# A change to a kernel

A Trainium2 kernel in Tile. Each change is traced through the code before it is run; then its result is given, and at the end why.

## The inputs

From the reference program:

~~~python
kernel_name = 'mk_gps_d4_gnn_r8_c858e6'
~~~

The reference program's inputs, by name, type and shape:

~~~text
x: float32 [1250, 512]
src: int32 [21250]
dst: int32 [21250]
edge_attr_2: float32 [21250, 2]
edge_weight: float32 [21250]
L0_gnn_Wl: float32 [3, 512, 512]
L0_gnn_bl: float32 [3, 512]
L0_gnn_Wr: float32 [3, 512, 512]
L0_gnn_br: float32 [3, 512]
L0_gnn_We: float32 [3, 2, 512]
L0_gnn_att: float32 [3, 512]
L0_gnn_b_out: float32 [3, 512]
L0_gnn_gamma: float32 [3, 512]
L0_gnn_beta: float32 [3, 512]
L0_mix_W_qkv: float32 [512, 1536]
L0_mix_W_out: float32 [512, 512]
L0_mix_b_out: float32 [512]
L0_ffn_gate_w: float32 [1, 512, 8]
L0_ffn_experts: float32 [8, 512, 512]
L1_gnn_W1: float32 [512, 1024]
L1_gnn_att_src1: float32 [4, 256]
L1_gnn_att_dst1: float32 [4, 256]
L1_gnn_b1: float32 [1024]
L1_gnn_W2: float32 [1024, 1024]
L1_gnn_att_src2: float32 [4, 256]
L1_gnn_att_dst2: float32 [4, 256]
L1_gnn_b2: float32 [1024]
L1_gnn_fcW: float32 [1024, 512]
L1_gnn_fcb: float32 [512]
L1_mix_Wq: float32 [512, 512]
L1_mix_Wk: float32 [512, 512]
L1_mix_Wv: float32 [512, 512]
L1_mix_W1: float32 [512, 512]
L1_mix_W2: float32 [512, 512]
L1_ffn_gate_w: float32 [8, 512]
L1_ffn_gate_b: float32 [8]
L1_ffn_sw1: float32 [2, 256, 512]
L1_ffn_sb1: float32 [2, 256]
L1_ffn_sw2: float32 [2, 512, 256]
L1_ffn_sb2: float32 [2, 512]
L1_ffn_rw1: float32 [8, 256, 512]
L1_ffn_rb1: float32 [8, 256]
L1_ffn_rw2: float32 [8, 512, 256]
L1_ffn_rb2: float32 [8, 512]
L2_gnn_W_bases: float32 [512, 256]
L2_gnn_W_comb: float32 [512, 32]
L2_gnn_b_comb: float32 [32]
L2_gnn_conv_bias: float32 [512]
L2_gnn_W_res: float32 [512, 512]
L2_gnn_b_res: float32 [512]
L2_gnn_gamma: float32 [512]
L2_gnn_beta: float32 [512]
L2_mix_W_qkv: float32 [1536, 512]
L2_mix_W_out: float32 [512, 512]
L2_mix_b_out: float32 [512]
L2_ffn_rc_w1: float32 [512, 512, 3]
L2_ffn_rc_b1: float32 [512]
L2_ffn_rc_w2: float32 [10, 512, 3]
L2_ffn_rc_b2: float32 [10]
L2_ffn_sh_w1: float32 [256, 512, 9]
L2_ffn_sh_b1: float32 [256]
L2_ffn_sh_w2: float32 [512, 256, 1]
L2_ffn_sh_b2: float32 [512]
L2_ffn_e_w1: float32 [10, 512, 256]
L2_ffn_e_b1: float32 [10, 256]
L2_ffn_e_w2: float32 [10, 256, 512]
L2_ffn_e_b2: float32 [10, 512]
L2_ffn_ln_g: float32 [512]
L2_ffn_ln_b: float32 [512]
L3_gnn_W: float32 [512, 512]
L3_gnn_b: float32 [512]
L3_mix_w_qkv: float32 [1536, 512]
L3_mix_w_out: float32 [512, 512]
L3_mix_b_out: float32 [512]
L3_ffn_Wg: float32 [512, 32]
L3_ffn_W1: float32 [32, 512, 512]
L3_ffn_b1: float32 [32, 512]
L3_ffn_W2: float32 [32, 512, 512]
L3_ffn_b2: float32 [32, 512]
~~~

## The kernel

This version passes the check below. Parts that the changes do not touch are left out, as marked.

~~~python
from contextlib import ExitStack
import numpy as np
import concourse.bacc as bacc
import concourse.bass as bass
import concourse.tile as tile
from concourse import mybir
from concourse.bass_utils import run_bass_kernel_spmd
F32 = mybir.dt.float32
BF16 = mybir.dt.bfloat16
F16 = mybir.dt.float16
I32 = mybir.dt.int32
U32 = mybir.dt.uint32
U16 = mybir.dt.uint16
# ... lines 14 to 17 left out
D = 512
NT = 10
NP = NT * 128
# ... lines 21 to 25 left out
BIG = 1.0e30
SLICES = ((0, 512), (512, 512), (1024, 256))
CSL = ((0, 417), (417, 417), (834, 416))
CAP = 98
def rows(t):
    return LAST if t == NT - 1 else 128
class Net:
    def __init__(self, ctx, tc, I):
        self.tc, self.nc, self.I = tc, tc.nc, I
        nc = self.nc
        self.const = ctx.enter_context(tc.tile_pool(name="const", bufs=1))
        self.dram = ctx.enter_context(
            tc.tile_pool(name="dram", bufs=1, space=bass.MemoryType.DRAM))
        self.wp = ctx.enter_context(tc.tile_pool(name="weights", bufs=4))
        self.bp = ctx.enter_context(tc.tile_pool(name="biases", bufs=5))
        self.ps = ctx.enter_context(
            tc.tile_pool(name="psum", bufs=4, space=bass.MemoryType.PSUM))
        self.sm = ctx.enter_context(tc.tile_pool(name="small", bufs=2))
# ... lines 44 to 61 left out
        nc.vector.tensor_scalar(self.tri, ji, pi, None, op0=ALU.is_gt)
# ... lines 63 to 69 left out
    def mm(self, shape=(128, 512), dt=F32):
        return self.ps.tile(list(shape), dt, tag="mm", name="mm")
    def tp(self, shape, dt=F32):
        return self.ps.tile(list(shape), dt, tag="tp", name="tp")
    def evac(self, out, psum):
        self._evac ^= 1
        if self._evac:
            self.nc.scalar.copy(out, psum)
        else:
            self.nc.vector.tensor_copy(out, psum)
    def weight(self, src, k, n):
        w = self.wp.tile([128, k, n], F32, tag="w", name="w")
        self.nc.sync.dma_start(w, src.rearrange("(k p) n -> p k n", p=128))
        return w
    def rowvec(self, src, n=D):
        b = self.bp.tile([128, n], F32, tag="b", name="b")
        self.nc.sync.dma_start(b, src.unsqueeze(0).to_broadcast([128, n]))
        return b
# ... lines 88 to 91 left out
    def transpose_tile(self, dst, src, n=4):
        p = self.tp([128, n, 128])
        for c in range(n):
            self.nc.tensor.transpose(p[:, c, :], src[:, c * 128:(c + 1) * 128], self.ident)
        self.evac(dst, p)
    def transpose_all(self, dst, src):
        for t in range(NT):
            self.transpose_tile(dst[:, :, t * 128:(t + 1) * 128], src[:, t, :])
    def nat(self, xT, w, t, k=4, n0=0, n=512):
        p = self.mm([128, n])
        for c in range(k):
            self.nc.tensor.matmul(p, lhsT=xT[:, c, t * 128:(t + 1) * 128],
                                  rhs=w[:, c, n0:n0 + n], start=c == 0, stop=c == k - 1)
        return p
    def feat(self, w, xT, f, s, n, k=4):
        p = self.mm([128, n])
        for c in range(k):
            self.nc.tensor.matmul(p, lhsT=w[:, c, f * 128:(f + 1) * 128],
                                  rhs=xT[:, c, s:s + n], start=c == 0, stop=c == k - 1)
        return p
    def add_to_x(self, t, src):
        r = rows(t)
        self.nc.vector.tensor_tensor(self.x[:r, t, :], self.x[:r, t, :], src[:r], op=ALU.add)
    def stats(self, src, n=NT, eps=1e-5):
# ... lines 116 to 124 left out
        nc.vector.reciprocal(rs, rs)
        return mv, rs
    def layernorm(self, xn, xnT=None):
        mv, rs = self.stats(self.x)
        for t in range(NT):
            self.nc.vector.tensor_scalar(xn[:, t, :], self.x[:, t, :], mv[:, t, 0:1],
                                         rs[:, t:t + 1], op0=ALU.subtract, op1=ALU.mult)
            if xnT is not None:
                self.transpose_tile(xnT[:, :, t * 128:(t + 1) * 128], xn[:, t, :])
# ... lines 134 to 144 left out
    def bcast_T(self, dst, col):
        p = self.tp([128, 128])
        self.nc.tensor.transpose(p, col.to_broadcast([128, 128]), self.ident)
        self.evac(dst, p)
    def sort_edges(self):
# ... lines 150 to 156 left out
        tab = self.dram.tile([128 * T, 8], F32, name="edge_table")
        rowtab = self.dram.tile([128 * EC, 1], I32, name="row_table")
        with self.tc.tile_pool(name="sort", bufs=1) as p:
# ... lines 160 to 207 left out
            nc.vector.tensor_tensor(start, end, nt, op=ALU.subtract)
# ... lines 209 to 261 left out
    def count_edges(self, NB):
        nc = self.nc
        self.ctab = self.dram.tile([NP, NP + 4], F32, name="ctab")
        with self.tc.tile_pool(name="count", bufs=3) as p, \
                self.tc.tile_pool(name="count1", bufs=1) as p1:
            wide = p1.tile([128, NP], F16, name="wide")
# ... lines 268 to 282 left out
            for t in range(T):
# ... lines 284 to 287 left out
                for s, n in SLICES:
                    m = self.mm([128, n])
# ... lines 290 to 296 left out
                nc.scalar.activation(NB[:, t, :], q, AF.Copy, bias=-BIG, scale=BIG)
# ... lines 298 to 308 left out
            cm = p1.tile([128, NT], F32, name="cm")
            nc.vector.tensor_scalar(cm, s4[:, :, 2], 1.0, None, op0=ALU.max)
            nc.vector.reciprocal(cm, cm)
            mean = p1.tile([128, NT, 2], F32, name="mean")
            nc.vector.tensor_tensor(mean, s4[:, :, 0:2],
                                    cm.unsqueeze(2).to_broadcast([128, NT, 2]), op=ALU.mult)
            mtab = self.dram.tile([128 * T, 2], F32, name="mtab")
            mrec = p1.tile([128, T, 2], F32, name="mrec")
# ... lines 317 to 321 left out
            mrec2 = p1.tile([128, T, 2], F32, name="mrec2")
            nc.sync.dma_start(mrec2, mtab.rearrange("(p t) r -> p t r", t=T))
            nc.vector.tensor_tensor(self.rec[:, :, 3:5], self.rec[:, :, 3:5], mrec2, op=ALU.add)
    def linear_attention(self, xT, w_qkv, w_out, b_out, qscale, finish):
        nc = self.nc
        def phi(out, psum, n, scale):
            m = tmp.tile([128, 512], F32, tag="m", name="m")
            r = tmp.tile([128, 512], F32, tag="r", name="r")
            if scale == 1.0:
                nc.vector.tensor_scalar(m[:, :n], psum, 0.0, None, op0=ALU.min)
            else:
                nc.vector.tensor_scalar(m[:, :n], psum, scale, 0.0, op0=ALU.mult, op1=ALU.min)
            nc.scalar.activation(r[:, :n], psum, AF.Relu, scale=scale)
            nc.scalar.activation(m[:, :n], m[:, :n], AF.Exp)
            nc.vector.tensor_tensor(out, m[:, :n], r[:, :n], op=ALU.add)
        with self.tc.tile_pool(name="la", bufs=1) as p, \
                self.tc.tile_pool(name="latmp", bufs=2) as tmp:
            wk = self.weight(w_qkv[:, D:2 * D], 4, D)
            wv = self.weight(w_qkv[:, 2 * D:3 * D], 4, D)
            wq = self.weight(w_qkv[:, 0:D], 4, D)
# ... lines 342 to 344 left out
            for t in range(NT):
                phi(k[:, t, :], self.nat(xT, wk, t), D, 1.0)
                self.evac(v[:, t, :], self.nat(xT, wv, t))
            for f in range(4):
                for s, n in SLICES:
                    phi(q[:, f, s:s + n], self.feat(wq, xT, f, s, n), n, qscale)
            wo = self.weight(w_out, 4, D)
            bo = self.rowvec(b_out)
            kv = p.tile([128, 4, 128], F32, name="kv")
            ks = p.tile([128, 4, 128], F32, name="ks")
            for f in range(4):
                fs = slice(f * 128, (f + 1) * 128)
                a = self.mm([128, 128])
# ... lines 358 to 361 left out
                b = self.mm([128, 128])
# ... lines 363 to 368 left out
            for f in range(4):
                for s, n in SLICES:
                    num = self.mm([128, n])
                    nc.tensor.matmul(num, lhsT=kv[:, f, :], rhs=q[:, f, s:s + n],
                                     start=True, stop=True)
                    dps = self.mm([128, n])
# ... lines 375 to 377 left out
                    finish(den[:, :n], dps)
                    nc.vector.reciprocal(den[:, :n], den[:, :n])
                    nc.vector.tensor_tensor(q[:, f, s:s + n], num, den[:, :n], op=ALU.mult)
            for t in range(NT):
                o = tmp.tile([128, D], F32, tag="r", name="o")
                nc.vector.tensor_tensor(o, self.nat(q, wo, t), bo, op=ALU.add)
                self.add_to_x(t, o)
    def gatv2(self, k, cur, curT, NB, last):
        nc, I = self.nc, self.I
        tl = self.dram.tile([NP, D], F32, name="xl%d" % k)
        tr = self.dram.tile([NP, D], F32, name="xr%d" % k)
        H = self.dram.tile([NP, D + 1], F32, name="h%d" % k)
        wl = self.weight(I["L0_gnn_Wl"][k], 4, D)
        bl = self.rowvec(I["L0_gnn_bl"][k])
        wr = self.weight(I["L0_gnn_Wr"][k], 4, D)
        br = self.rowvec(I["L0_gnn_br"][k])
        att = self.rowvec(I["L0_gnn_att"][k])
        reset = self.reset
        with self.tc.tile_pool(name="gat", bufs=3) as p:
            we = self.bp.tile([128, D], F32, tag="b", name="we")[:2, :]
            nc.sync.dma_start(we, I["L0_gnn_We"][k])
            for t in range(NT):
                for w, b, dst in ((wl, bl, tl), (wr, br, tr)):
                    o = p.tile([128, D], F32, tag="s", name="o")
                    nc.vector.tensor_tensor(o, self.nat(curT, w, t), b, op=ALU.add)
                    nc.scalar.dma_start(dst[t * 128:(t + 1) * 128, :], o)
            mprev = p.tile([128, 1], F32, tag="m", name="m")
            nc.vector.memset(mprev, -BIG)
# ... lines 406 to 419 left out
            def right(t):
                xl, xr, ea = st[t]
                m = self.mm()
# ... lines 423 to 425 left out
            def logits(t):
# ... lines 427 to 431 left out
                junk = p.tile([128, D], F32, tag="s", name="junk")
                nc.vector.scalar_tensor_tensor(junk, s, 1.0, att, op0=ALU.mult, op1=ALU.mult,
                                               accum_out=lg)
                st[t] = [xl, lg]
            def spread(t):
                xl, lg = st[t]
                lr = self.tp([128, 128])
                nc.tensor.transpose(lr, lg.to_broadcast([128, 128]), self.ident)
                st[t] = [xl, lr]
            def weights(t):
# ... lines 442 to 446 left out
                nc.vector.tensor_tensor_reduce(out=z, in0=lr, in1=NB[:, t, :], op0=ALU.add,
                                               op1=ALU.max, scale=1.0, scalar=m0, accum_out=m1)
                neg = p.tile([128, 1], F32, tag="neg", name="neg")
                nc.vector.tensor_scalar(neg, m1, -1.0, None, op0=ALU.mult)
                w = p.tile([128, 128], F32, tag="w", name="w")
                den = p.tile([128, 1], F32, tag="den", name="den", bufs=5)
                nc.scalar.activation(w, z, AF.Exp, bias=neg, accum_out=den)
                sc = p.tile([128, 1], F32, tag="sc", name="sc", bufs=5)
                nc.scalar.activation(sc, m0, AF.Exp, bias=neg)
# ... lines 456 to 464 left out
            def mix(t):
                xl, wT, den, sc = st[t]
                y = self.mm()
# ... lines 468 to 479 left out
            stages = ((mix, 7), (turn, 6), (spread, 5), (right, 3), (weights, 5), (logits, 4),
# ... lines 481 to 485 left out
        with self.tc.tile_pool(name="gato", bufs=2) as p:
            b = self.rowvec(I["L0_gnn_b_out"][k])
            ga = self.rowvec(I["L0_gnn_gamma"][k])
            be = self.rowvec(I["L0_gnn_beta"][k])
            for t in range(NT):
# ... lines 491 to 494 left out
                nc.vector.reciprocal(r, r)
# ... lines 496 to 499 left out
            for t in range(NT):
                if last:
                    self.add_to_x(t, cur[:, t, :])
                else:
                    self.transpose_tile(curT[:, :, t * 128:(t + 1) * 128], cur[:, t, :])
    def norm_relu(self, cur, gamma, beta):
        nc = self.nc
        mv, rs = self.stats(cur)
        for t in range(NT):
            c = cur[:, t, :]
            nc.vector.tensor_scalar(c, c, mv[:, t, 0:1], rs[:, t:t + 1],
                                    op0=ALU.subtract, op1=ALU.mult)
            nc.gpsimd.tensor_tensor(c, c, gamma, op=ALU.mult)
            nc.gpsimd.tensor_tensor(c, c, beta, op=ALU.add)
            nc.scalar.activation(c, c, AF.Relu)
    def layer0_attn(self):
        nc, I = self.nc, self.I
        with self.tc.tile_pool(name="l0", bufs=1) as p:
            xn = p.tile([128, NT, D], F32, name="xn")
            xnT = p.tile([128, 4, NP], F32, name="xnT")
            self.sort_edges()
            self.layernorm(xn, xnT)
            self.linear_attention(
                xnT, I["L0_mix_W_qkv"], I["L0_mix_W_out"], I["L0_mix_b_out"], 1.0,
                lambda o, d: nc.vector.tensor_scalar(o, d, 1e-6, None, op0=ALU.add))
            with self.tc.tile_pool(name="nb", bufs=1) as pb:
                NB = pb.tile([128, T, 128], BF16, name="NB")
                self.reset = pb.tile([128, T], F32, name="reset")
                nc.vector.tensor_scalar(self.reset, self.same, -1.0, 2.0 * BIG,
# ... lines 529 to 531 left out
                for k in range(3):
                    self.gatv2(k, xn, xnT, NB, k == 2)
# ... lines 534 to 540 left out
    def store_x(self, dst):
        nc = self.nc
        main = (NT - 1) * 128
        nc.sync.dma_start(dst[:main, :].rearrange("(t p) d -> p t d", p=128),
                          self.x[:, :NT - 1, :])
        nc.scalar.dma_start(dst[main:, :], self.x[:LAST, NT - 1, :])
    def layer0_ffn(self):
        nc, I = self.nc, self.I
        M = N // 8
        with self.tc.tile_pool(name="l0f", bufs=1) as p, \
                self.tc.tile_pool(name="l0ft", bufs=2) as tmp:
            xn = p.tile([128, NT, D], F32, name="xn")
            xnT = p.tile([128, 4, NP], F32, name="xnT")
            self.layernorm(xn, xnT)
# ... lines 555 to 558 left out
            for t in range(NT):
                r = rows(t)
                g = self.nat(xnT, gw, t, n=8)
                nc.vector.tensor_scalar(K[:r, t, :], g[:r], 1e-10, None, op0=ALU.max)
            for it in range(8):
# ... lines 564 to 568 left out
                nc.vector.reciprocal(cs, cs)
                nc.vector.tensor_tensor(K, K, cs.unsqueeze(1).to_broadcast([128, NT, 8]),
# ... lines 571 to 574 left out
                nc.vector.reciprocal(rs, rs)
                nc.vector.tensor_tensor(K, K, rs.unsqueeze(2).to_broadcast([128, NT, 8]),
                                        op=ALU.mult)
            KT = p.tile([8, NP], F32, name="KT")
            for t in range(NT):
                q = self.tp([8, 128])
                nc.tensor.transpose(q, K[:, t, :], self.ident)
                self.evac(KT[:, t * 128:(t + 1) * 128], q)
# ... lines 583 to 599 left out
            nc.vector.scalar_tensor_tensor(sel[:, 0, :N], KT[:, :N], 0.5, sel[:, 1, :N],
                                           op0=ALU.is_gt, op1=ALU.mult)
# ... lines 602 to 612 left out
            nc.vector.reciprocal(cnt, cnt)
            nc.vector.tensor_tensor(G, G, cnt.unsqueeze(2).to_broadcast([128, NT, 8]),
                                    op=ALU.mult)
            for e in range(8):
                w = self.weight(I["L0_ffn_experts"][e], 4, D)
                for t in range(NT):
                    self.add_scaled(t, self.nat(xnT, w, t), G[:, t, e:e + 1])
# ... lines 620 to 623 left out
    def global_attention(self, xn, xnT):
        nc, I = self.nc, self.I
        with self.tc.tile_pool(name="ga", bufs=3) as big, \
                self.tc.tile_pool(name="ga1", bufs=1) as p1, \
                self.tc.tile_pool(name="gatmp", bufs=3) as tmp:
            def large(shape):
                return big.tile(shape, F32, tag="big", name="big")
            wk = self.weight(I["L1_mix_WkT"], 4, D)
            kT = large([128, 4, NP])
            mx = p1.tile([128, 4], F32, name="mx")
            sm = p1.tile([128, 4], F32, name="sm")
            for f in range(4):
                for s, n in SLICES:
                    self.evac(kT[:, f, s:s + n], self.feat(wk, xnT, f, s, n))
                nc.vector.tensor_reduce(mx[:, f:f + 1], kT[:, f, :N], AX.X, ALU.max)
                nc.vector.tensor_scalar(mx[:, f:f + 1], mx[:, f:f + 1], -1.0, None, op0=ALU.mult)
                nc.scalar.activation(kT[:, f, :N], kT[:, f, :N], AF.Exp, bias=mx[:, f:f + 1],
                                     accum_out=sm[:, f:f + 1])
            nc.vector.reciprocal(sm, sm)
            ke = large([128, NT, D])
            for t in range(NT):
                q = self.tp([128, 4, 128])
                for f in range(4):
                    nc.tensor.transpose(q[:, f, :], kT[:, f, t * 128:(t + 1) * 128], self.ident)
                self.evac(ke[:, t, :].rearrange("p (f d) -> p f d", f=4), q)
            wv = self.weight(I["L1_mix_WvT"], 4, D)
            v = large([128, NT, D])
            for t in range(NT):
                self.evac(v[:, t, :], self.nat(xnT, wv, t))
            ctx = p1.tile([128, 4, D], F32, name="ctx")
            for f in range(4):
                c = self.mm()
                for t in range(NT):
                    r = rows(t)
                    nc.tensor.matmul(c, lhsT=ke[:r, t, f * 128:(f + 1) * 128], rhs=v[:r, t, :],
                                     start=t == 0, stop=t == NT - 1)
                nc.vector.tensor_scalar(ctx[:, f, :], c, sm[:, f:f + 1], None, op0=ALU.mult)
            wq = self.weight(I["L1_mix_WqT"], 4, D)
            qT = large([128, 4, NP])
            for t in range(NT):
                q = self.nat(xnT, wq, t)
                m = tmp.tile([128, 1], F32, tag="m", name="m")
                nc.vector.tensor_reduce(m, q, AX.X, ALU.max)
                nc.vector.tensor_scalar(m, m, -1.0, None, op0=ALU.mult)
                z = tmp.tile([128, 1], F32, tag="z", name="z")
                e = tmp.tile([128, D], F32, tag="e", name="e")
                nc.scalar.activation(e, q, AF.Exp, bias=m, accum_out=z)
                nc.vector.reciprocal(z, z)
                nc.vector.tensor_scalar(e, e, z, float(D) ** -0.5, op0=ALU.mult, op1=ALU.mult)
                self.transpose_tile(qT[:, :, t * 128:(t + 1) * 128], e)
            yT = large([128, 4, NP])
            for t in range(NT):
                a = self.nat(qT, ctx, t)
                nc.vector.tensor_tensor(xn[:, t, :], xn[:, t, :], a, op=ALU.add)
                self.transpose_tile(yT[:, :, t * 128:(t + 1) * 128], xn[:, t, :])
            w1 = self.weight(I["L1_mix_W1T"], 4, D)
            zT = large([128, 4, NP])
            for f in range(4):
                for s, n in SLICES:
                    self.evac(zT[:, f, s:s + n], self.feat(w1, yT, f, s, n))
            w2 = self.weight(I["L1_mix_W2T"], 4, D)
            for t in range(NT):
                r = rows(t)
                nc.gpsimd.tensor_tensor(self.x[:r, t, :], self.x[:r, t, :], xn[:r, t, :],
                                        op=ALU.add)
                self.add_to_x(t, self.nat(zT, w2, t))
    def attention_logits(self, xT, k, src, a_src, a_dst, a):
        nc, I = self.nc, self.I
        with self.tc.tile_pool(name="al", bufs=2) as p, \
                self.tc.tile_pool(name="al1", bufs=1) as p1:
            wa = p1.tile([128, k, 8], F32, name="wa")
            for h in range(4):
                w = self.weight(I[src][:, h * 256:(h + 1) * 256], k, 256)
                for i, name in enumerate((a_src, a_dst)):
                    att = self.rowvec(I[name][h], 256)
                    for c in range(k):
                        junk = p.tile([128, 256], F32, tag="junk", name="junk")
                        nc.vector.scalar_tensor_tensor(
                            junk, w[:, c, :], 1.0, att, op0=ALU.mult, op1=ALU.mult,
                            accum_out=wa[:, c, i * 4 + h:i * 4 + h + 1])
            for t in range(NT):
                self.evac(a[:, t, :], self.nat(xT, wa, t, k=k, n=8))
    def spread_rows(self, dst, cols):
        n = cols.shape[1]
        for i in range(0, n, 4):
            m = min(4, n - i)
            q = self.tp([128, m, 128])
            for j in range(m):
# ... lines 712 to 831 stand in the diff
        m8 = p.tile([128, 8], F32, tag="m8", name="m8")
        nc.vector.max(m8, v)
        i8 = p.tile([128, 8], U32, tag="i8", name="i8")
        nc.vector.max_index(i8, m8, v)
        f8 = p.tile([128, 8], F32, tag="f8", name="f8")
        nc.vector.tensor_copy(f8, i8)
        oh = []
        for j in range(2):
            o = p.tile([128, n], F32, tag="oh%d" % j, name="oh")
            nc.vector.tensor_scalar(o, self.iota[:, :n], f8[:, j:j + 1], None, op0=ALU.is_equal)
            oh.append(o)
        return m8, f8, oh
    def softmax(self, p, psum, n, bias=None):
        nc = self.nc
        e = p.tile([128, n], F32, tag="sme", name="sme")
        if bias is not None:
            nc.vector.tensor_tensor(e, psum, bias, op=ALU.add)
        else:
            nc.vector.tensor_copy(e, psum)
        m = p.tile([128, 1], F32, tag="smm", name="smm")
        nc.vector.tensor_reduce(m, e, AX.X, ALU.max)
        nc.vector.tensor_scalar(m, m, -1.0, None, op0=ALU.mult)
        z = p.tile([128, 1], F32, tag="smz", name="smz")
        nc.scalar.activation(e, e, AF.Exp, bias=m, accum_out=z)
        nc.vector.reciprocal(z, z)
        nc.vector.tensor_scalar(e, e, z, None, op0=ALU.mult)
        return e
    def layer1_ffn(self):
        nc, I = self.nc, self.I
        with self.tc.tile_pool(name="l1f", bufs=1) as p, \
                self.tc.tile_pool(name="l1ft", bufs=2) as tmp:
            xn = p.tile([128, NT, D], F32, name="xn")
            xnT = p.tile([128, 4, NP], F32, name="xnT")
            self.layernorm(xn, xnT)
            gw = p.tile([128, 4, 8], F32, name="gw")
            nc.sync.dma_start(gw, I["L1_ffn_gate_wT"].rearrange("(k p) n -> p k n", p=128))
            gb = self.rowvec(I["L1_ffn_gate_b"], 8)
            cw = p.tile([128, NT, 8], F32, name="cw")
            cwT = p.tile([10, NP], F32, name="cwT")
            nc.vector.memset(cwT, 1.0)
            b2 = p.tile([10, D], F32, name="b2")
            nc.sync.dma_start(b2[:8, :], I["L1_ffn_rb2"])
            nc.sync.dma_start(b2[8:10, :], I["L1_ffn_sb2"])
            for t in range(NT):
                pr = self.softmax(tmp, self.nat(xnT, gw, t, n=8), 8, gb)
                m8, f8, oh = self.top2(tmp, pr)
                nc.vector.tensor_scalar(cw[:, t, :], oh[0], m8[:, 0:1], None, op0=ALU.mult)
                nc.vector.scalar_tensor_tensor(cw[:, t, :], oh[1], m8[:, 1:2], cw[:, t, :],
                                               op0=ALU.mult, op1=ALU.add)
                q = self.tp([8, 128])
                nc.tensor.transpose(q, cw[:, t, :], self.ident)
                self.evac(cwT[:8, t * 128:(t + 1) * 128], q)
            def hidden(w1, b1):
                w = self.weight(w1, 4, 256)
                b = self.colvec(b1, 2)
                hT = tmp.tile([128, 2, NP], F32, tag="hT", name="hT", bufs=3)
                for f in range(2):
                    for s, n in SLICES:
                        nc.scalar.activation(hT[:, f, s:s + n], self.feat(w, xnT, f, s, n),
                                             AF.Gelu, bias=b[:, f:f + 1])
                return hT
            hs, ws = [], []
            for i in range(2):
                hs.append(hidden(I["L1_ffn_sw1T"][i], I["L1_ffn_sb1"][i]))
                ws.append(self.weight(I["L1_ffn_sw2T"][i], 2, D))
            for t in range(NT):
                ts = slice(t * 128, (t + 1) * 128)
                y = self.mm()
                for i in range(2):
                    for f in range(2):
                        nc.tensor.matmul(y, lhsT=hs[i][:, f, ts], rhs=ws[i][:, f, :],
                                         start=i + f == 0, stop=False)
                nc.tensor.matmul(y, lhsT=cwT[:, ts], rhs=b2, start=False, stop=True)
                self.add_to_x(t, y)
            for e in range(8):
                hT = hidden(I["L1_ffn_rw1T"][e], I["L1_ffn_rb1"][e])
                w = self.weight(I["L1_ffn_rw2T"][e], 2, D)
                for t in range(NT):
                    self.add_scaled(t, self.nat(hT, w, t, k=2), cw[:, t, e:e + 1])
    def layer2_attn(self):
        nc, I = self.nc, self.I
        with self.tc.tile_pool(name="l2", bufs=1) as p:
            xnT = p.tile([128, 4, NP], F32, name="xnT")
            with self.tc.tile_pool(name="l2n", bufs=1) as pn:
                xn = pn.tile([128, NT, D], F32, name="xn")
                self.layernorm(xn, xnT)
            self.linear_attention(
                xnT, I["L2_mix_W_qkvT"], I["L2_mix_W_outT"], I["L2_mix_b_out"], 1.0,
                lambda o, d: nc.vector.tensor_scalar(o, d, 1e-4, None, op0=ALU.max))
            with self.tc.tile_pool(name="egc", bufs=2) as tmp, \
                    self.tc.tile_pool(name="egc1", bufs=1) as p1:
                dinv = p1.tile([128, NT], F32, name="dinv")
# ... lines 924 to 926 left out
                nc.vector.reciprocal(dinv, dinv)
                wb = self.weight(I["L2_gnn_W_bases"], 4, 256)
                wc = self.weight(I["L2_gnn_W_comb"], 4, 32)
                wr = self.weight(I["L2_gnn_W_res"], 4, D)
                bc = self.rowvec(I["L2_gnn_b_comb"], 32)
                b1 = self.rowvec(I["L2_gnn_conv_bias"])
                b2 = self.rowvec(I["L2_gnn_b_res"])
                bases = p1.tile([128, NT, 256], F32, name="bases")
                comb = p1.tile([128, NT, 32], F32, name="comb")
                for t in range(NT):
                    nc.vector.tensor_scalar(bases[:, t, :], self.nat(xnT, wb, t, n=256),
                                            dinv[:, t:t + 1], None, op0=ALU.mult)
                    nc.vector.tensor_tensor(comb[:, t, :], self.nat(xnT, wc, t, n=32), bc,
                                            op=ALU.add)
                out = p1.tile([128, NT, D], F32, name="out")
                for t in range(NT):
                    o = out[:, t, :]
                    nc.vector.tensor_tensor(o, self.nat(xnT, wr, t), b1, op=ALU.add)
# ... lines 945 to 949 left out
                    y = self.mm([128, 256])
# ... lines 951 to 957 left out
                    for b in range(4):
                        m = tmp.tile([128, 8, 64], F32, tag="m", name="m")
                        nc.vector.tensor_tensor(
                            m, wt[:, :, b:b + 1].to_broadcast([128, 8, 64]),
                            ag[:, b:b + 1, :].to_broadcast([128, 8, 64]), op=ALU.mult)
                        nc.gpsimd.tensor_tensor(o, o, m.rearrange("p h f -> p (h f)"),
                                                op=ALU.add)
                self.norm_relu(out, self.rowvec(I["L2_gnn_gamma"]),
                               self.rowvec(I["L2_gnn_beta"]))
                for t in range(NT):
                    self.add_to_x(t, out[:, t, :])
    def layer2_ffn(self):
        nc, I = self.nc, self.I
        with self.tc.tile_pool(name="l2f", bufs=1) as p:
# ... lines 972 to 975 left out
            xT = xp[:, :, 4:4 + NP]
            self.layernorm(z, xT)
# ... lines 978 to 987 left out
            with self.tc.tile_pool(name="l2c", bufs=2) as cp, \
                    self.tc.tile_pool(name="l2c1", bufs=1) as cp1:
# ... lines 990 to 993 left out
                for f in range(4):
                    w = cp.tile([128, 12, 128], F32, tag="cw", name="cw")
                    nc.sync.dma_start(w, I["L2_ffn_rc_w1p"][f])
                    for s, n in CSL:
                        y = self.mm([128, n])
                        conv(y, w, xp, 3, 3, s, n)
                        nc.scalar.activation(rc[:, f, 1 + s:1 + s + n], y, AF.Gelu,
                                             bias=b1[:, f:f + 1])
# ... lines 1002 to 1004 left out
                nc.sync.dma_start(rb2, I["L2_ffn_rc_b2"].unsqueeze(1))
                for s, n in CSL:
                    y = self.mm([10, n])
# ... lines 1008 to 1010 left out
                for f in range(2):
                    w = cp.tile([128, 36, 128], F32, tag="cw", name="cw")
                    nc.sync.dma_start(w, I["L2_ffn_sh_w1p"][f])
                    for s, n in CSL:
                        y = self.mm([128, n])
                        conv(y, w, xp, 9, 0, s, n)
                        nc.scalar.activation(sh[:, f, s:s + n], y, AF.Silu, bias=sb1[:, f:f + 1])
# ... lines 1018 to 1022 left out
            nc.sync.dma_start(b2[10:11, :], I["L2_ffn_sh_b2"].unsqueeze(0))
            ws = self.weight(I["L2_ffn_sh_w2T"], 2, D)
            with self.tc.tile_pool(name="l2ft", bufs=2) as tmp:
                for t in range(NT):
# ... lines 1027 to 1032 left out
                    neg = tmp.tile([128, 1], F32, tag="neg", name="neg")
                    nc.vector.tensor_scalar(neg, m8[:, 0:1], -1.0, None, op0=ALU.mult)
                    ev = tmp.tile([128, 2], F32, tag="ev", name="ev")
                    tot = tmp.tile([128, 1], F32, tag="tot", name="tot")
                    nc.scalar.activation(ev, m8[:, 0:2], AF.Exp, bias=neg, accum_out=tot)
                    nc.vector.reciprocal(tot, tot)
# ... lines 1039 to 1045 left out
                    self.evac(gT[:10, ts], q)
                    y = self.mm()
# ... lines 1048 to 1052 left out
                for e in range(10):
                    w1 = self.weight(I["L2_ffn_e_w1"][e], 4, 256)
                    b1 = self.colvec(I["L2_ffn_e_b1"][e], 2)
                    w2 = self.weight(I["L2_ffn_e_w2"][e], 2, D)
                    hT = tmp.tile([128, 2, NP], F32, tag="hT", name="hT")
                    for f in range(2):
                        for s, n in SLICES:
                            y = self.feat(w1, xT, f, s, n)
# ... lines 1061 to 1064 left out
                            nc.scalar.activation(r[:, :n], y, AF.Relu, bias=b1[:, f:f + 1])
                            nc.scalar.activation(m[:, :n], m[:, :n], AF.Exp)
                            nc.vector.scalar_tensor_tensor(hT[:, f, s:s + n], m[:, :n], -1.0,
                                                           r[:, :n], op0=ALU.add, op1=ALU.add)
                    for t in range(NT):
                        nc.vector.scalar_tensor_tensor(z[:, t, :], self.nat(hT, w2, t, k=2),
                                                       gates[:, t, e:e + 1], z[:, t, :],
                                                       op0=ALU.mult, op1=ALU.add)
                ga = self.rowvec(I["L2_ffn_ln_g"])
                be = self.rowvec(I["L2_ffn_ln_b"])
                mv, rs = self.stats(z)
                for t in range(NT):
                    c = z[:, t, :]
                    nc.vector.tensor_scalar(c, c, mv[:, t, 0:1], rs[:, t:t + 1],
                                            op0=ALU.subtract, op1=ALU.mult)
                    nc.gpsimd.tensor_tensor(c, c, ga, op=ALU.mult)
                    nc.gpsimd.tensor_tensor(c, c, be, op=ALU.add)
                    self.add_to_x(t, c)
    def layer3_attn(self):
        nc, I = self.nc, self.I
        with self.tc.tile_pool(name="l3", bufs=1) as p:
            xnT = p.tile([128, 4, NP], F32, name="xnT")
            with self.tc.tile_pool(name="l3n", bufs=1) as pn:
                xn = pn.tile([128, NT, D], F32, name="xn")
                self.layernorm(xn, xnT)
            th = self.dram.tile([NP, D], F32, name="gcn_h")
            H = self.dram.tile([NP, D], F32, name="gcn_sum")
            with self.tc.tile_pool(name="gcn", bufs=3) as tmp:
                deg = self.s4[:, :, 3]
                pos = p.tile([128, NT], F32, name="pos")
                nc.vector.tensor_scalar(pos, deg, 0.0, None, op0=ALU.is_gt)
# ... lines 1096 to 1099 left out
                nc.vector.reciprocal(dinv, dinv)
                nc.vector.tensor_tensor(dinv, dinv, pos, op=ALU.mult)
                w = self.weight(I["L3_gnn_W"], 4, D)
                for t in range(NT):
                    o = tmp.tile([128, D], F32, tag="o", name="o")
                    nc.vector.tensor_scalar(o, self.nat(xnT, w, t), dinv[:, t:t + 1], None,
# ... lines 1106 to 1109 left out
                for t in range(T):
# ... lines 1111 to 1115 left out
                    y = self.mm()
# ... lines 1117 to 1122 left out
            self.linear_attention(
                xnT, I["L3_mix_w_qkvT"], I["L3_mix_w_outT"], I["L3_mix_b_out"], 0.125,
                lambda o, d: nc.vector.tensor_scalar(o, d, 1e-8, None, op0=ALU.add))
            with self.tc.tile_pool(name="gcno", bufs=3) as tmp:
                b = self.rowvec(I["L3_gnn_b"])
                for t in range(NT):
# ... lines 1129 to 1132 left out
                    self.add_to_x(t, h)
    def layer3_ffn(self):
        nc, I = self.nc, self.I
        NE, ROWS = 32, 32 * CAP
        buf = self.dram.tile([ROWS, D], F32, name="moe_in")
        obuf = self.dram.tile([ROWS, D], F32, name="moe_out")
        with self.tc.tile_pool(name="l3f", bufs=1) as p, \
                self.tc.tile_pool(name="l3ft", bufs=3) as tmp:
# ... lines 1141 to 1145 left out
            xn = p.tile([128, NT, D], F32, name="xn")
# ... lines 1147 to 1149 left out
            with self.tc.tile_pool(name="l3r", bufs=1) as pr:
                xnT = pr.tile([128, 4, NP], F32, name="xnT")
                self.layernorm(xn, xnT)
                wg = self.weight(I["L3_ffn_Wg"], 4, NE)
                seen = pr.tile([128, NE], F32, name="seen")
                nc.vector.memset(seen, 0.0)
                for t in range(NT):
                    pb = self.softmax(tmp, self.nat(xnT, wg, t, n=NE), NE)
                    m8, f8, oh = self.top2(tmp, pb)
# ... lines 1159 to 1161 left out
                    nc.vector.reciprocal(s, s)
# ... lines 1163 to 1169 left out
                    for j in range(2):
                        junk = tmp.tile([128, NE], F32, tag="junk", name="junk")
                        nc.vector.scalar_tensor_tensor(junk, rank, 1.0, oh[j], op0=ALU.mult,
                                                       op1=ALU.mult, accum_out=pos[:, j:j + 1])
                    nc.vector.tensor_tensor(seen, seen, both, op=ALU.add)
                    keep = tmp.tile([128, 2], F32, tag="keep", name="keep")
                    nc.vector.tensor_scalar(keep, pos, float(CAP), None, op0=ALU.is_lt)
                    nc.vector.tensor_tensor(w0[:, t, :], w0[:, t, :], keep, op=ALU.mult)
                    nc.vector.tensor_scalar(keep, keep, -65536.0, 65536.0, op0=ALU.mult,
                                            op1=ALU.add)
                    nc.vector.tensor_tensor(pos, pos, keep, op=ALU.add)
# ... lines 1181 to 1184 left out
                    for j in range(2):
                        self.scatter(buf, destI[:r, t, j:j + 1], xn[:r, t, :], "moe")
            b1 = p.tile([128, NE, 4], F32, name="b1")
            nc.sync.dma_start(b1, I["L3_ffn_b1p"])
            for e in range(NE):
                w1 = self.weight(I["L3_ffn_W1"][e], 4, D)
                w2 = self.weight(I["L3_ffn_W2"][e], 4, D)
                b2 = self.rowvec(I["L3_ffn_b2"][e])
# ... lines 1193 to 1195 left out
                xT = tmp.tile([128, 4, CAP], F32, tag="xT", name="xT")
# ... lines 1197 to 1200 left out
                self.evac(xT, q)
                hT = tmp.tile([128, 4, CAP], F32, tag="hT", name="hT")
                for f in range(4):
                    nc.scalar.activation(hT[:, f, :], self.feat(w1, xT, f, 0, CAP), AF.Relu,
                                         bias=b1[:, e, f:f + 1])
                y = self.mm([CAP, D])
                for f in range(4):
                    nc.tensor.matmul(y, lhsT=hT[:, f, :], rhs=w2[:, f, :],
# ... lines 1209 to 1219 left out
            nc.vector.tensor_tensor(w0, w0, some.unsqueeze(2).to_broadcast([128, NT, 2]),
                                    op=ALU.mult)
            for t in range(NT):
                self.add_scaled(t, xn[:, t, :], none[:, t:t + 1])
# ... lines 1224 to 1227 left out
def layout(inputs):
    a = {k: np.asarray(v) for k, v in inputs.items()}
    n = 128 * EC
    src, dst = np.zeros(n, np.int32), np.full(n, 4096, np.int32)
    src[:E], dst[:E] = a.pop("src"), a.pop("dst")
    src[E:E2] = dst[E:E2] = np.arange(N)
# ... lines 1234 to 1238 left out
    a["src2"], a["dst2"] = src.reshape(128, EC), dst.reshape(128, EC)
# ... lines 1240 to 1253 left out
def kernel(**inputs):
    arrays = layout(inputs)
    nc = bacc.Bacc("TRN2", target_bir_lowering=False, num_devices=1)
    I = {k: nc.dram_tensor(k, v.shape, mybir.dt.from_np(v.dtype), kind="ExternalInput").ap()
         for k, v in arrays.items()}
    out = nc.dram_tensor("out", (N, D), F32, kind="ExternalOutput").ap()
    with tile.TileContext(nc) as tc, ExitStack() as ctx:
# ... lines 1261 to 1273 left out
~~~

## The check

Each version is built for the chip and then run in the instruction-level simulator with its race detector on. The run must end, and the outputs must be finite and agree with the reference within bounds. A version can fail by a data race, a semaphore race, a deadlock, NaN or inf, wrong values, a read of memory that it has not written, or a refusal by the build. The simulator fills memory that was never written with NaN and refuses most reads of bytes that still belong to an earlier tile. Tile gives a tile its slot at its first write; tiles of one tag take their slots in the order in which the code first writes them, while other ready work may be reordered; a deadlock over slots is found when the kernel is built.

## Change 1, to the kernel above

~~~diff
--- before.py
+++ after.py
@@ -712,120 +712,128 @@
                 self.nc.tensor.transpose(q[:, j, :], cols[:, i + j:i + j + 1]
                                          .to_broadcast([128, 128]), self.ident)
             self.evac(dst[:, i * 128:(i + m) * 128].rearrange("p (m j) -> p m j", m=m), q)
-    def largest_logits(self, a, top, C):
+    def load_counts(self, C, ntab):
         nc = self.nc
-        with self.tc.tile_pool(name="ll", bufs=2) as p, \
-                self.tc.tile_pool(name="ll1", bufs=1) as p1:
-            ar = p1.tile([128, 4, NP], F32, name="ar")
-            for h in range(4):
-                self.spread_rows(ar[:, h, :], a[:, :, h])
-            low = p1.tile([128, 1], F32, name="low")
-            nc.vector.memset(low, -3.0 * BIG)
+        with self.tc.tile_pool(name="lc", bufs=3) as p:
             for t in range(NT):
                 ct = p.tile([128, NP], F32, tag="ct", name="ct")
                 nc.sync.dma_start(ct, self.ctab[t * 128:(t + 1) * 128, :NP])
                 self.transpose_counts(C[:, :, t * 128:(t + 1) * 128], ct)
-                neg = p.tile([128, NP], F32, tag="neg", name="neg")
+                neg = p.tile([128, NP], BF16, tag="neg", name="neg")
                 nc.vector.tensor_scalar(neg, ct, 0.0, -BIG, op0=ALU.is_equal, op1=ALU.mult)
-                for h in range(4):
-                    junk = p.tile([128, NP], F32, tag="junk", name="junk")
-                    nc.vector.tensor_tensor_reduce(out=junk, in0=ar[:, h, :], in1=neg,
-                                                   op0=ALU.add, op1=ALU.max, scale=1.0,
-                                                   scalar=low, accum_out=top[:, t, h:h + 1])
-            nc.vector.tensor_tensor(top, top, a[:, :, 4:8], op=ALU.add)
-            nc.vector.scalar_tensor_tensor(top, top, 0.2, top, op0=ALU.mult, op1=ALU.max)
+                nc.scalar.dma_start(ntab[t * 128:(t + 1) * 128, :], neg)
+    def largest_logits(self, p, a, ntab, h, top):
+        nc = self.nc
+        ar = p.tile([128, NP], F32, tag="ar", name="ar")
+        self.spread_rows(ar, a[:, :, h])
+        for t in range(NT):
+            neg = p.tile([128, NP], BF16, tag="neg", name="neg", bufs=3)
+            nc.sync.dma_start(neg, ntab[t * 128:(t + 1) * 128, :])
+            junk = p.tile([128, NP], F32, tag="junk", name="junk", bufs=1)
+            nc.vector.tensor_tensor_reduce(out=junk, in0=ar, in1=neg, op0=ALU.add, op1=ALU.max,
+                                           scale=1.0, scalar=self.low,
+                                           accum_out=top[:, t:t + 1])
+        nc.vector.scalar_tensor_tensor(top, top, -0.5 * BIG, top, op0=ALU.is_gt, op1=ALU.mult)
+        nc.vector.tensor_tensor(top, top, a[:, :, 4 + h], op=ALU.add)
+        nc.vector.scalar_tensor_tensor(top, top, 0.2, top, op0=ALU.mult, op1=ALU.max)
     def transpose_counts(self, dst, ct):
         for s in range(0, NT, 4):
             m = min(4, NT - s)
             self.transpose_tile(dst[:, s:s + m, :], ct[:, s * 128:(s + m) * 128], m)
-    def gat_dense(self, xT, k, layer, finish):
+    def gat_dense(self, xT, k, layer, C, ntab, finish):
         nc, I = self.nc, self.I
         names = ["L1_gnn_%s%d" % (n, layer) for n in ("W", "att_src", "att_dst", "b")]
         with self.tc.tile_pool(name="gd", bufs=2) as p, \
                 self.tc.tile_pool(name="gd1", bufs=1) as p1:
             a = p1.tile([128, NT, 8], F32, name="a")
             self.attention_logits(xT, k, names[0], names[1], names[2], a)
-            top = p1.tile([128, NT, 4], F32, name="top")
-            C = p1.tile([128, NT, NP], U16, name="C")
-            self.largest_logits(a, top, C)
-            with self.tc.tile_pool(name="gdh", bufs=2) as q, \
-                    self.tc.tile_pool(name="gdh1", bufs=1) as q1:
-                for h in range(4):
-                    w = self.weight(I[names[0]][:, h * 256:(h + 1) * 256], k, 256)
-                    bias = self.rowvec(I[names[3]][h * 256:(h + 1) * 256], 256)
-                    hh = q1.tile([128, NT, 257], F32, tag="hh", name="hh")
-                    nc.vector.memset(hh[:, :, 256:], 1.0)
-                    for t in range(NT):
-                        self.evac(hh[:, t, :256], self.nat(xT, w, t, k=k, n=256))
-                    for c in range(5):
-                        drow = q.tile([128, 256], F32, tag="drow", name="drow")
-                        self.spread_rows(drow, a[:, 2 * c:2 * c + 2, 4 + h])
-                        crow = q.tile([128, 256], F32, tag="crow", name="crow")
-                        self.spread_rows(crow, top[:, 2 * c:2 * c + 2, h])
-                        ex = q.tile([128, NT, 256], F32, tag="ex", name="ex")
-                        for s in range(0, NT, 5):
-                            u = q.tile([128, 5, 256], F32, tag="u", name="u")
-                            for j in range(5):
-                                nc.vector.tensor_scalar(u[:, j, :], drow, a[:, s + j, h:h + 1],
-                                                        None, op0=ALU.add)
-                            nc.vector.scalar_tensor_tensor(u, u, 0.2, u, op0=ALU.mult,
-                                                           op1=ALU.max)
-                            nc.gpsimd.tensor_tensor(
-                                u, crow.unsqueeze(1).to_broadcast([128, 5, 256]), u,
-                                op=ALU.subtract)
-                            nc.scalar.activation(u, u, AF.Relu)
-                            nc.scalar.activation(u, u, AF.Exp, scale=-1.0)
-                            nc.vector.tensor_tensor(ex[:, s:s + 5, :], u,
-                                                    C[:, s:s + 5, c * 256:(c + 1) * 256],
-                                                    op=ALU.mult)
-                        for i in range(2):
-                            y = self.mm([128, 257])
-                            for s in range(NT):
-                                nc.tensor.matmul(y, lhsT=ex[:, s, i * 128:(i + 1) * 128],
-                                                 rhs=hh[:, s, :], start=s == 0, stop=s == NT - 1)
-                            r = p.tile([128, 1], F32, tag="r", name="r")
-                            nc.vector.tensor_scalar(r, y[:, 256:], 1e-16, None, op0=ALU.add)
-                            nc.vector.reciprocal(r, r)
-                            o = p.tile([128, 256], F32, tag="o", name="o")
-                            nc.vector.scalar_tensor_tensor(o, y[:, :256], r, bias, op0=ALU.mult,
-                                                           op1=ALU.add)
-                            nc.scalar.activation(o, o, AF.Relu)
-                            finish(h, 2 * c + i, o)
+            a2 = p1.tile([128, NT, 8], F32, name="a2")
+            nc.vector.tensor_scalar(a2, a, 0.2, None, op0=ALU.mult)
+            for h in range(4):
+                w = self.weight(I[names[0]][:, h * 256:(h + 1) * 256], k, 256)
+                bias = self.rowvec(I[names[3]][h * 256:(h + 1) * 256], 256)
+                top = p.tile([128, NT], F32, tag="top", name="top")
+                self.largest_logits(p, a, ntab, h, top)
+                d1 = p.tile([128, NT], F32, tag="d1", name="d1")
+                nc.vector.tensor_tensor(d1, a[:, :, 4 + h], top, op=ALU.subtract)
+                d2 = p.tile([128, NT], F32, tag="d2", name="d2")
+                nc.vector.tensor_tensor(d2, a2[:, :, 4 + h], top, op=ALU.subtract)
+                hh = p1.tile([128, NT, 257], F32, tag="hh", name="hh")
+                nc.vector.memset(hh[:, :, 256:], 1.0)
+                for t in range(NT):
+                    self.evac(hh[:, t, :256], self.nat(xT, w, t, k=k, n=256))
+                for s0, n in SLICES:
+                    m, t0 = n // 128, s0 // 128
+                    r1 = p.tile([128, 512], F32, tag="r1", name="r1")
+                    self.spread_rows(r1[:, :n], d1[:, t0:t0 + m])
+                    r2 = p.tile([128, 512], F32, tag="r2", name="r2")
+                    self.spread_rows(r2[:, :n], d2[:, t0:t0 + m])
+                    ys = [self.mm([128, 257]) for i in range(m)]
+                    for s in range(NT):
+                        e1 = p.tile([128, 512], F32, tag="e1", name="e1", bufs=6)
+                        nc.scalar.activation(e1[:, :n], r1[:, :n], AF.Exp, bias=a[:, s, h:h + 1])
+                        e2 = p.tile([128, 512], F32, tag="e2", name="e2", bufs=4)
+                        nc.scalar.activation(e2[:, :n], r2[:, :n], AF.Exp, bias=a2[:, s, h:h + 1])
+                        nc.vector.tensor_tensor(e1[:, :n], e1[:, :n], e2[:, :n], op=ALU.max)
+                        nc.vector.scalar_tensor_tensor(e1[:, :n], e1[:, :n], 1.0,
+                                                       C[:, s, s0:s0 + n],
+                                                       op0=ALU.min, op1=ALU.mult)
+                        for i in range(m):
+                            nc.tensor.matmul(ys[i], lhsT=e1[:, i * 128:(i + 1) * 128],
+                                             rhs=hh[:, s, :], start=s == 0, stop=s == NT - 1)
+                    for i in range(m):
+                        y = ys[i]
+                        r = p.tile([128, 1], F32, tag="r", name="r")
+                        nc.vector.tensor_scalar(r, y[:, 256:], 1e-16, None, op0=ALU.add)
+                        nc.vector.reciprocal(r, r)
+                        o = p.tile([128, 256], F32, tag="o", name="o")
+                        nc.vector.scalar_tensor_tensor(o, y[:, :256], r, bias, op0=ALU.mult,
+                                                       op1=ALU.add)
+                        nc.scalar.activation(o, o, AF.Relu)
+                        finish(h, t0 + i, o)
     def layer1_attn(self):
         nc, I = self.nc, self.I
         h1 = self.dram.tile([1024, NP], F32, name="h1")
-        with self.tc.tile_pool(name="l1a", bufs=1) as p:
-            xnT = p.tile([128, 4, NP], F32, name="xnT")
-            with self.tc.tile_pool(name="l1b", bufs=1) as pb:
-                xn = pb.tile([128, NT, D], F32, name="xn")
-                self.layernorm(xn, xnT)
-                self.global_attention(xn, xnT)
-            with self.tc.tile_pool(name="l1c", bufs=3) as po:
-                def keep(h, t, o):
+        ntab = self.dram.tile([NP, NP], BF16, name="ntab")
+        with ExitStack() as late:
+            with self.tc.tile_pool(name="l1a", bufs=1) as p:
+                xnT = p.tile([128, 4, NP], F32, name="xnT")
+                with self.tc.tile_pool(name="l1b", bufs=1) as pb:
+                    xn = pb.tile([128, NT, D], F32, name="xn")
+                    self.layernorm(xn, xnT)
+                    self.global_attention(xn, xnT)
+                pg = late.enter_context(self.tc.tile_pool(name="l1g", bufs=1, side="right"))
+                C = pg.tile([128, NT, NP], U16, name="C")
+                self.low = pg.tile([128, 1], F32, name="low")
+                nc.vector.memset(self.low, -3.0 * BIG)
+                self.load_counts(C, ntab)
+                with self.tc.tile_pool(name="l1c", bufs=3) as po:
+                    def keep(h, t, o):
+                        oT = po.tile([128, 2, 128], F32, tag="oT", name="oT")
+                        self.transpose_tile(oT, o, 2)
+                        dst = h1[h * 256:(h + 1) * 256, t * 128:(t + 1) * 128]
+                        nc.sync.dma_start(dst.rearrange("(c p) n -> p c n", p=128), oT)
+                    self.gat_dense(xnT, 4, 1, C, ntab, keep)
+            with self.tc.tile_pool(name="l1d", bufs=1) as p, \
+                    self.tc.tile_pool(name="l1e", bufs=2) as po:
+                hT = p.tile([128, 8, NP], F32, name="hT")
+                for c in range(8):
+                    nc.sync.dma_start(hT[:, c, :], h1[c * 128:(c + 1) * 128, :])
+                fcb = self.rowvec(I["L1_gnn_fcb"])
+                for t in range(NT):
+                    self.add_to_x(t, fcb)
+                fcw = {}
+                def project(h, t, o):
+                    if h not in fcw:
+                        fcw[h] = self.weight(I["L1_gnn_fcW"][h * 256:(h + 1) * 256, :], 2, D)
                     oT = po.tile([128, 2, 128], F32, tag="oT", name="oT")
                     self.transpose_tile(oT, o, 2)
-                    dst = h1[h * 256:(h + 1) * 256, t * 128:(t + 1) * 128]
-                    nc.sync.dma_start(dst.rearrange("(c p) n -> p c n", p=128), oT)
-                self.gat_dense(xnT, 4, 1, keep)
-        with self.tc.tile_pool(name="l1d", bufs=1) as p, \
-                self.tc.tile_pool(name="l1e", bufs=2) as po:
-            hT = p.tile([128, 8, NP], F32, name="hT")
-            nc.sync.dma_start(hT, h1.rearrange("(c p) n -> p c n", p=128))
-            fcb = self.rowvec(I["L1_gnn_fcb"])
-            for t in range(NT):
-                self.add_to_x(t, fcb)
-            fcw = {}
-            def project(h, t, o):
-                if h not in fcw:
-                    fcw[h] = self.weight(I["L1_gnn_fcW"][h * 256:(h + 1) * 256, :], 2, D)
-                oT = po.tile([128, 2, 128], F32, tag="oT", name="oT")
-                self.transpose_tile(oT, o, 2)
-                y = self.mm()
-                for c in range(2):
-                    nc.tensor.matmul(y, lhsT=oT[:, c, :], rhs=fcw[h][:, c, :],
-                                     start=c == 0, stop=c == 1)
-                self.add_to_x(t, y)
-            self.gat_dense(hT, 8, 2, project)
+                    y = self.mm()
+                    for c in range(2):
+                        nc.tensor.matmul(y, lhsT=oT[:, c, :], rhs=fcw[h][:, c, :],
+                                         start=c == 0, stop=c == 1)
+                    self.add_to_x(t, y)
+                self.gat_dense(hT, 8, 2, C, ntab, project)
     def top2(self, p, v):
         nc = self.nc
         n = v.shape[1]
~~~

### Trace

**Step 1. Inventory.**
- `largest_logits` is split. `load_counts` (pool "lc", bufs=3) loads `ct`, fills `C`, and stores a BF16 `neg` into DRAM `ntab`.
- The new `largest_logits` works on one head: tags `ar`, `neg` (3), `junk` (1), output `top[:, t:t+1]`, scalar `self.low`, plus an `is_gt` clean-up.
- `gat_dense` takes `C` and `ntab`. It adds `a2`, `d1`, `d2`, `r1`, `r2`, `e1` (6) and `e2` (4), and holds up to four "mm" PSUM tiles in `ys`. The gpsimd subtract and the Relu on `u` go.
- `layer1_attn` adds `ntab`, the right-side pool "l1g" with `C` and `low`, and loads `hT` in eight DMAs.

**Step 2. `load_counts`.** At t=0, `ct` is [128,1280] F32 from `self.ctab[0:128, :NP]`, and `transpose_counts` runs with m=4,4,2. At s=8, `dst[:, 8:10, :]` meets `p[:, 0:2, :]`, so the shapes match. `neg` is 0 or -1e30; BF16 has the exponent range for that, and only its magnitude matters. The store has the same dtype on both sides, so its scalar queue (HWDGE) does no cast. The last trip, t=9, covers rows 1152 to 1279, so all 1280 rows of `ntab` are written.

**Step 3. Can a read of `ntab` overtake its write?** The Trainium skill says two DMAs are ordered only by a completion semaphore, not by queue. Here the store is on `nc.scalar` and the load on `nc.sync`. `ntab` comes from `self.dram.tile`, so the framework records the write and makes the load wait. `tl` and `h1` are DRAM tiles of the same kind. Closed by `ntab = self.dram.tile([NP, NP], BF16, name="ntab")`.

**Step 4. `largest_logits`.** `self.spread_rows(ar, a[:, :, h])` has ten columns: i=0 and i=4 with m=4, i=8 with m=2, filling columns 0 to 1279. `neg` is loaded before its use. The reduce takes F32 and BF16 inputs and writes F32, so the running maximum is not in low precision. Each t writes one column of `top`, and all ten are written before the [128,10] operations. `self.low` gets its memset before `load_counts`. With `junk` at one slot, successive reductions on VectorE rewrite it; nobody reads it, so this costs no progress.

**Step 5. Rows with no edge.** The maximum is about -1e30. `(top > -0.5*BIG) * top` gives a zero instead. Adding `a[:, :, 4 + h]` and applying `max(0.2*top, top)` gives a finite value. Without this, `d1` would be about 2e29 and Exp would overflow; the `is_gt` line prevents that. For a row with edges the factor is 1 and `top` is unchanged.

**Step 6. Is the new formula the old one?** With s = src + dst, `e1 = exp(src + dst - top)` and `e2 = exp(0.2 src + 0.2 dst - top)`. Exp is increasing, so the larger is `exp(max(s, 0.2s) - top)`. The old code computed `exp(-relu(top - leaky))`, which is `min(1, exp(leaky - top))`. `op0=ALU.min` with 1.0 gives the same. A non-edge may exceed 1 but is clamped before it meets a zero of `C`; even an infinite `e1` would become 1 and then 0. Edge logits are at most `top` up to rounding. Values agree.

**Step 7. Indices of the slices.** (0,512): m=4, t0=0. (512,512): m=4, t0=4. (1024,256): m=2, t0=8, where only `[:256]` of `r1`, `r2`, `e1` and `e2` is written and read. The tiles covered are 0-3, 4-7, 8-9, each finished once per head. In the lhsT, partition is source and column is destination, matching `hh[:, s, :]`. Biases `a[:, s, h:h+1]` are [128,1] pointers in SBUF.

**Step 8. PSUM.** "mm" and "tp" have four slots each, and a [128,512] F32 tile is 2048 B, one bank: 8 banks in all. `ys` with m=4 takes all four "mm" slots. Do interleaved groups clear each other? `start=s == 0` clears bits over its own bank only, and each ys[i] has a bank of its own. The 257 columns take 1028 B.

**Step 9. Deadlock over "mm"?** During the s loop nothing else asks for "mm": `spread_rows` uses "tp". After s=9, ys[0] is read by the `r` and `o` operations, then `project` asks for a fifth "mm" tile. Those reads depend on nothing later, so slot 0 becomes free first. For i=1 to 3, the matching ys[i] is likewise already read, and `add_to_x` drains the projection. The next slice first writes ys[0..3] in code order after these. No cycle.

**Step 10. SBUF slots.** At s=6, e1 number 7 needs the first `e1`, whose four matmuls precede it in code. e2 number 5 needs only an earlier max. `hh` has one slot: the next head's memset waits for the last matmuls, none of which need the next head. "w" has four slots; head h needs `w`, then `fcw[h]`, each dying within that head. `att` and `bias` fit the five "b" slots.

**Step 11. Space, second `gat_dense`.** "l1g" 25,600 + 32; `hT` 40,960; `oT` 2,048; "gd1" 10,280 + 640. "gd": `ar` 10,240, `neg` 7,680, `junk` 5,120, `r1`/`r2` 8,192, `e1` 12,288, `e2` 8,192, `o` 2,048, small ones about 450; together about 54,200. Sum about 133,800. Weights 32,768, biases 10,240 and `x` 20,480 make about 197,300, and a nested `attention_logits` adds about 2,300. Against about 212,800 usable bytes, some 13,200 remain for the rest of const and "small". Their sizes are left out, so the total cannot be closed, but no printed line exceeds the limit.

**Step 12. Pool lifetimes.** "l1g" opens with `side="right"` while "l1a" is open, then "l1a" closes and "l1d" opens on the other side. The `late` stack closes last, so `C`, `low` and their readers share a lifetime. Whether the right side reuses bytes of closed "l1b" pools is a tracked release. `h1` is complete in rows 0-1023 before the eight loads; c=7 reads 896 to 1023.

**Step 13. Weighing.** Nothing found fails on the printed lines. The riskiest new access is the four-bank hold of `ys`; it is closed by the `y[:, 256:]` and `y[:, :256]` reads standing before `finish(h, t0 + i, o)`. What remains is the unprinted const total and the acceptance of the right-side pool. The forecast is that the version will pass.

Verdict before the run: it passes the check (chance of passing: 82 in 100).

### Result

The version passed the check. It also gave the right result on a Trainium2 chip.

## Why change 1 passed

A near version produced NaN or inf:

~~~text
NonfiniteError: dt.float32@r1_36057_set:[[512, 128], [1, 256]]_acted has 3840 nonfinite elements, 11.71875%
~~~

From that version to this one:

~~~diff
--- before.py
+++ after.py
@@ -734,4 +734,5 @@
                                            scale=1.0, scalar=self.low,
                                            accum_out=top[:, t:t + 1])
+        nc.vector.scalar_tensor_tensor(top, top, -0.5 * BIG, top, op0=ALU.is_gt, op1=ALU.mult)
         nc.vector.tensor_tensor(top, top, a[:, :, 4 + h], op=ALU.add)
         nc.vector.scalar_tensor_tensor(top, top, 0.2, top, op0=ALU.mult, op1=ALU.max)
~~~

The fragile place is a destination with no edge, where every source gets `-BIG`. Before the added line, `top` is about -1e30. After `0.2, top, op0=ALU.mult, op1=ALU.max` it is about -2e29, so `d1` is about +2e29. `AF.Exp` over `r1[:, :n]` then overflows. The old code had no such exponent: it took `AF.Relu` and then `AF.Exp` with `scale=-1.0`, which never exceeds 1.

The near version lacks only `nc.vector.scalar_tensor_tensor(top, top, -0.5 * BIG, top, op0=ALU.is_gt, op1=ALU.mult)`. Its message names `r1` at 256 columns, the slice `(1024, 256)`. 3840 of 128 × 256 = 32768 elements is 11.71875%, or 30 columns on 128 partitions. `CSL` covers 417 + 417 + 416 = 1250 nodes and `NP` is 1280, so the 30 columns are very likely the padding nodes.

With the line, the comparison yields 0 for these nodes, `top` becomes the finite leaky value of `a[:, :, 4 + h]`, and real maxima stay unchanged. The rule comes from the check and the message: a nonfinite intermediate fails, although `op0=ALU.min` with 1.0 and the zero in `C` come later. What the near version gives on a chip is not run.

The trace in hindsight. Step 5 decided it: it gave 2e29 for `d1` and named the `is_gt` line. Step 6 is false where it says "even an infinite `e1` would become 1 and then 0" as if this were harmless. The clamp is arithmetically so, but the near version stopped with 3840 nonfinite elements despite that same clamp. Step 13 names the four-bank hold of `ys` as the riskiest access; the near run points to the exponent that step 5 closed. Step 11 rested on const and "small" sizes left out, and step 12 guessed at the release behind the right-side pool; the pass settles both for this build. The pass also settles that non-edge exponents stay finite on these inputs, which step 6 never bounded. The recounted space sums, slots and slices hold.

To carry over. When a bounded exponent such as `exp(-relu(...))` is rewritten as separate exponentials clamped afterwards, evaluate each exponential for masked or padding rows before the clamp. This check rejects an inf on the way even where a later min and zero would remove it.
